# A change to a kernel

A Trainium2 kernel in raw Bass. Each change is traced through the code before it is run; then its result is given, and at the end why.

## The inputs

From the reference program:

~~~python
kernel_name = 'mk_conv_attn_hybrid_d2_conv_nchw128_r4_a0959e'
~~~

The reference program's inputs, by name, type and shape:

~~~text
x: float32 [32, 32, 16, 25]
L0_conv_A_learned: float32 [25, 25]
L0_conv_A_flat: float32 [25, 25]
L0_conv_A_intra: float32 [25, 25]
L0_conv_A_inter: float32 [25, 25]
L0_conv_Wgc: float32 [32, 32]
L0_conv_bn_gc: float32 [4, 32]
L0_conv_Wb1: float32 [8, 32]
L0_conv_bn_b1: float32 [4, 8]
L0_conv_Wt1: float32 [8, 8, 5]
L0_conv_bn_t1: float32 [4, 8]
L0_conv_Wb2: float32 [8, 32]
L0_conv_bn_b2: float32 [4, 8]
L0_conv_Wt2: float32 [8, 8, 5]
L0_conv_bn_t2: float32 [4, 8]
L0_conv_Wb3: float32 [8, 32]
L0_conv_bn_b3: float32 [4, 8]
L0_conv_bn_p3: float32 [4, 8]
L0_conv_Wb4: float32 [8, 32]
L0_conv_bn_b4: float32 [4, 8]
L1_attn_rotation_params: float32 [1024]
L1_attn_entangle_params: float32 [1024]
L1_attn_Wq: float32 [32, 32]
L1_attn_Wk: float32 [32, 32]
L1_attn_Wv: float32 [32, 32]
L1_ffn_W: float32 [32, 32]
L1_ffn_V: float32 [32, 32]
L1_ffn_gamma: float32 [32]
L1_ffn_beta: float32 [32]
~~~

## The kernel

This version passes the check below. Parts that the changes do not touch are left out, as marked.

~~~python
from contextlib import ExitStack
import numpy as np
import concourse.bass as bass
from concourse import mybir
F32 = mybir.dt.float32
BF16 = mybir.dt.bfloat16
I32 = mybir.dt.int32
ALU = mybir.AluOpType
ACT = mybir.ActivationFunctionType
B, C, T, V = 32, 32, 16, 25
N = T * V
NB = 4
G = B // NB
PAIRS = G // 2
P = NB * C
BR, CB, K = 4, C // 4, 5
CH = C // 2
TT, MT = 4, 100
OUTER = (-2, -1, 1, 2)
PAD = 4 * V
EPS = 1e-5
L = 10
NC = N // L
PLACES = 8
ROOM = 4
SKIP = 2
FILL = 256
FILLS_FIRST = 10
COLS = G * NC
CHAINS = ((0, 3), (3, 6), (6, 8))
WIDE = 3 * NC
FULL = N // P
TAIL = N - FULL * P
TILES = NB * FULL + 1
UNITS = FULL + 1
PROB = TILES * N
RB = 8
EP = 3
TWO_ONES = float(np.frombuffer(np.uint32(0x3F803F80).tobytes(), np.float32)[0])
ARENA = 13300
MEET = (2.0 ** -18) ** 2
COLUMNS = {}
def _place(at, *entries):
    for name, width in entries:
        COLUMNS[name] = (at, width)
        at += width
    return at
LATE_W = _place(0, ("center", P), ("mean", P), ("wT", P), ("w", P), ("vT", P), ("avg4", P), ("tail_ones", P),
                ("mix", P), ("branch", P), ("taps", 2 * P), ("middle", P), ("rotT", P), ("wqT", P), ("entT", P),
                ("wkT", P), ("wvT", P), ("sel", C))
ALL_W = _place(LATE_W, ("al", MT), ("alT", MT), ("intraT", MT), ("interT", MT), ("flatT", MT), ("ident", P),
               ("bn_g", 3), ("bn_b", 3), ("bn_m", 3), ("bn_v", 3), ("keep", 3), ("pass", 3), ("not_first", 1),
               ("third", 1), ("gamma", 1), ("beta", 1), ("eps", 1), ("ones", C))
def build(nc, x_tok, x, consts, out):
    with ExitStack() as ctx:
        def sb(name, shape, dt=F32):
            return ctx.enter_context(nc.sbuf_tensor(name, shape, dt))
        def sem(name):
            return ctx.enter_context(nc.semaphore(name))
        cst = sb("cst", [P, ALL_W])
        def c_(name, rows=P):
            o, w = COLUMNS[name]
            return cst[0:rows, o:o + w]
        t0 = sb("t0", [P, G, N])
        vst = sb("vst", [P, G, TILES, C])
# ... lines 66 to 77 left out
        de = nc.dram_tensor("de", [PAIRS, P, N], BF16, kind="Internal").ap()
        scaled = nc.dram_tensor("scaled", [G, P, N], F32, kind="Internal").ap()
        prep = sb("prep", [P, 2 * P + 5 * MT])
        small = sb("small", [P, 64])
        stat = sb("stat", [P, G, 6])
        wc = sb("wc", [P, P])
        flag = sb("flag", [1, 1], I32)
        ps = ctx.enter_context(nc.psum_tensor("ps", [P, 8, 512], F32))
        sq = [sb(f"sq{h}", [P, N])[:, :] for h in range(2)]
        aq = prep[:, 0:2 * P].rearrange("p (k n) -> p k n", k=2)
        mlo = prep[0:MT, 2 * P:2 * P + 2 * MT].rearrange("p (k n) -> p k n", k=2)
        t2, ia, dd = (prep[0:MT, 2 * P + n * MT:2 * P + n * MT + MT] for n in (2, 3, 4))
        cut = [0]
        def piece(width, dt=F32):
            a = arena[:, cut[0]:cut[0] + width]
            cut[0] += width
            return a if dt == F32 else a.bitcast(dt)
        xks = piece(2 * TT * P).rearrange("p (g n) -> p g n", g=2)
        xk = [xks[:, h, :] for h in range(2)]
        y0 = [piece(N) for _ in range(2)]
        y4 = [piece(N) for _ in range(2)]
        zp = [piece(N + 2 * PAD) for _ in range(2)]
        tap_in = [[piece(N) for _ in range(2)] for _ in range(2)]
        mx, ts = y0, y4
        at_1 = max(cut[0], PROB)
        cut[0] = at_1
# ... lines 104 to 116 left out
        def col(n, w=1, rows=P):
            return small[0:rows, n:n + w]
        rowsum, dmax, dln, dcol = (col(n, 1, MT) for n in range(4))
        bn_ln, bn_r, bn_s, bn_ms, bn_h = (col(4 + 3 * n, 3) for n in range(5))
        bn_s2, bn_h2 = col(19, 3), col(22, 3)
        mv, tot, nvar, lnv, rsv, scl, shf, okc, shf_first = (
            col(25, 2), col(27, 2), *(col(n) for n in range(29, 36)))
        S_GC, S_Z, S_POST = 0, 1, 2
        plain_ready = sem("plain_ready")
        early_in, late_in, x_tok_in, x_in, e_out, sums_out, sums_in, out_done = (
            sem(n) for n in ("early_in", "late_in", "x_tok_in", "x_in", "e_out", "sums_out", "sums_in", "out_done"))
        e_in = [sem(f"e_in{i}") for i in range(PAIRS)]
        zeroed, abs_done, dve_c, act_c, pe_c, mlo_ready, prep_done, bn_ready, rows_ready, w2_made, w2_ready = (
            sem(n) for n in ("zeroed", "abs_done", "dve_c", "act_c", "pe_c", "mlo_ready", "prep_done", "bn_ready",
                             "rows_ready", "w2_made", "w2_ready"))
        (v_mixed, y0_ready, mixed, y_ready, branched, zp_ready, mx_ready, u_ready, u_act, pooled, tapped, ts_ready,
         t0_ready) = (
            sem(n) for n in ("v_mixed", "y0_ready", "mixed", "y_ready", "branched", "zp_ready", "mx_ready",
                             "u_ready", "u_act", "pooled", "tapped", "ts_ready", "t0_ready"))
        (centered, sq_ready, var_done, ln_ready, rstd_ready, xl_ready, kq_done, k1_ready, q1_ready,
         k_squared, q_copied, v_done, v_ready, vt_ready, e_done, es_ready, e_step, e_ready) = (
# ... lines 138 to 140 left out
        (s_done, st_done, e1_done, et_done, p_ready, pv_done, us_ready, spread_done, w2_done, rden_ready, nrm_ready, t1_ready) = (
            sem(n) for n in ("s_done", "st_done", "e1_done", "et_done", "p_ready", "pv_done", "us_ready", "spread_done", "w2_done",
                             "rden_ready", "nrm_ready", "t1_ready"))
        wc_done, wc_ready, centered2, cen_ready, sq2_ready, var2_done, ln2_ready, rs2_ready, wx_done, u2_ready, stat_ready = (
            sem(n) for n in ("wc_done", "wc_ready", "centered2", "cen_ready", "sq2_ready", "var2_done", "ln2_ready", "rs2_ready",
                             "wx_done", "u2_ready", "stat_ready"))
        log_ready = sem("log_ready")
        bn_c, bn_pe, bn_act, primed, cmp_c, cmp_pe, flag_ok, added = (
            sem(n) for n in ("bn_c", "bn_pe", "bn_act", "primed", "cmp_c", "cmp_pe", "flag_ok", "added"))
        start_ok = [sem(f"start_ok{h}") for h in range(len(CHAINS))]
        seeded = [sem(f"seeded{h}") for h in range(len(CHAINS))]
        pre = [sem(f"pre{h}") for h in range(len(CHAINS))]
        y_ok = [sem(f"y_ok{h}") for h in range(len(CHAINS))]
        E_LOADS = 2 * NB
        WARM_FIRST, WARM = 10, 2
        PRIMED = ROOM * WIDE
        PRIME_ORDER = (0, 2, 4, 1, 3, 5)
        FILL_BANK, SMALL_BANK = 6, 7
        LAST_STEP_ADDS = L - 1 + len(CHAINS)
        def by_step(t, s):
            return t[:, :, :].rearrange("p g (c s) -> p s (g c)", s=L)[:, bass.ds(s, 1), :].rearrange("p o n -> p (o n)")
        TAIL_BANK, PV_BANK, SUM_BANK, NORM_BANK = 4, 5, 6, 7
        LAST_W2, LAST_WX, LAST_NORM = {G - 2: 0, G - 1: 1}, {G - 3: 3, G - 2: 0, G - 1: 5}, {G - 2: 2, G - 1: 4}
        def place(sweep, s):
            return s - SKIP - 1 if sweep == 0 else s % PLACES
        def step_slot(h, p, steps=1):
            width = (CHAINS[h][1] - CHAINS[h][0]) * NC
            return ps[:, 2 * h + p // ROOM, width * (p % ROOM):width * (p % ROOM + steps)]
        def seed_count(sweep, s):
            return s // ROOM + (PLACES // ROOM + 1) * sweep if sweep else (s - SKIP - 1) // ROOM + 1
        def y_part(h, s):
            return yb[:, s, CHAINS[h][0]:CHAINS[h][1], :].rearrange("p g c -> p (g c)")
        def apart(eng):
            eng.wait_ge(early_in, 16)
        ACT_TAPS = (2, 3)
        def tap_input(par, j, k):
            o = PAD + V * OUTER[k] * (j + 1)
            return tap_in[par][j][C * k:C * k + C, :], zp[par][C * j:C * j + C, o:o + N]
        def at(t, g):
            return t[:, bass.ds(g, 1), :].rearrange("p o n -> p (o n)")
        block = ctx.enter_context(nc.Block())
        @block.sync
        def _(sp):
            sp.dma_start(cst[:, LATE_W:], consts[:, LATE_W:]).then_inc(early_in, 16)
            def load_tokens(i):
                sp.dma_start(xks[0:MT], x_tok[2 * i:2 * i + 2].rearrange("g p n -> p g n")).then_inc(x_tok_in, 16)
            def store_entropies(i):
                sp.wait_ge(e_ready, i + 1)
                sp.dma_start(de[i], ep[:, 2, :]).then_inc(e_out, 16)
            def spread_entropies(i, n):
                sp.wait_ge(e_out, 16 * (i + 1))
                dst = (ek, eq)[n]
                for b in range(NB):
                    sp.dma_start(
                        dst[C * b + EP * n:C * b + EP * n + EP, 2 * i:2 * i + 2, :],
                        de[i].rearrange("(g m r) n -> r g m n", g=2, m=2)[
                            RB * b:RB * b + EP, :, n, :]).then_inc(e_in[i], 16)
            load_tokens(0)
            sp.dma_start(cst[:, 0:LATE_W], consts[:, 0:LATE_W]).then_inc(late_in, 16)
# ... lines 200 to 207 left out
            def spread_sums(g):
                sp.wait_ge(us_ready, g + 1)
                sp.dma_start(scaled[g], us[g % 2][:, :]).then_inc(sums_out, 16)
                sp.wait_ge(sums_out, 16 * (g + 1))
                if g > 0:
                    sp.wait_ge(rden_ready, g)
                for b in range(NB):
                    sp.dma_start(sums[C * b:C * b + C, :],
                                 scaled[g, C * b + C - 1:C * b + C, :].partition_broadcast(C)).then_inc(sums_in, 16)
# ... lines 217 to 222 left out
            def store_output(sums):
                for h, (lo, hi) in enumerate(CHAINS):
                    sp.wait_ge(added, LAST_STEP_ADDS * (sums - 1) + L + h)
                    sp.dma_start(out[lo:hi].rearrange("g p n -> p g n"), outs[:, lo:hi, :]).then_inc(out_done, 16)
                sp.wait_ge(out_done, 16 * len(CHAINS) * sums)
            store_output(1)
            sp.wait_ge(flag_ok, 1)
# ... lines 230 to 232 left out
        def _(pool):
# ... lines 234 to 236 left out
            for n, (t, v) in enumerate(fills):
                if n:
                    pool.wait_ge(zeroed, n)
                nc.gpsimd.memset(t, v).then_inc(zeroed, 1)
            pool.wait_ge(zeroed, len(fills))
            pool.wait_ge(early_in, 16)
            def square_parts(i):
                a, b, f = (ep[:, s, :] for s in range(3))
                pool.wait_ge(es_ready, 2 * i + 2)
                if i:
                    pool.wait_ge(e_out, 16 * i)
                nc.gpsimd.tensor_tensor(a, es, c_("not_first").to_broadcast([P, N]), ALU.mult).then_inc(e_step, 1)
                pool.wait_ge(e_step, 3 * i + 1)
                nc.gpsimd.tensor_tensor(es, es, a, ALU.add).then_inc(e_step, 1)
                pool.wait_ge(e_step, 3 * i + 2)
                nc.gpsimd.tensor_tensor(b, es, c_("third").to_broadcast([P, N]), ALU.mult).then_inc(e_step, 1)
                pool.wait_ge(e_step, 3 * i + 3)
                nc.gpsimd.tensor_tensor(f, es, b, ALU.add).then_inc(e_ready, 1)
            def tail_values(g):
                pool.wait_ge(v_ready, g + 1)
                nc.gpsimd.tensor_tensor(
                    vt[:, g, :].rearrange("p (b c) -> p b c", b=NB),
                    vst[:, g, TILES - 1:TILES, :].to_broadcast([P, NB, C]),
                    c_("tail_ones").rearrange("p (b c) -> p b c", b=NB), ALU.mult).then_inc(vt_ready, 1)
# ... lines 261 to 265 left out
        def _(act):
            nc.scalar.preload_act_table_set("natural_log_exp_and_others")
            act.wait_ge(early_in, 16)
            nc.scalar.activation(dd, c_("al", MT), ACT.Abs, accum_out=rowsum)
            nc.scalar.activation(t2, c_("alT", MT), ACT.Abs).then_inc(abs_done, 1)
            nc.scalar.activation(bn_ln, c_("bn_v"), ACT.Ln, bias=c_("eps")).then_inc(act_c, 1)
            act.wait_ge(act_c, 1)
            nc.scalar.activation(bn_r, bn_ln, ACT.Exp, scale=-0.5).then_inc(act_c, 1)
            act.wait_ge(dve_c, 1)
            nc.scalar.activation(dln, dmax, ACT.Ln).then_inc(act_c, 1)
            act.wait_ge(act_c, 3)
            nc.scalar.activation(dcol, dln, ACT.Exp, scale=-0.5).then_inc(act_c, 1)
            act.wait_ge(bn_ready, 1)
            def y_relu(i):
                for par in range(2):
                    act.wait_ge(mixed, 2 * i + par + 1)
                    nc.scalar.activation(y4[par], ps[:, 2 * par + 1, 0:N], ACT.Relu, bias=bn_h2[:, S_GC:S_GC + 1],
                                         scale=bn_s2[:, S_GC:S_GC + 1]).then_inc(y_ready, 1)
            def z_part(par, lo, hi, f):
                return nc.scalar.activation(zp[par][lo:hi, PAD:PAD + N], ps[lo:hi, 2 * par, 0:N], f,
                                            bias=bn_h2[lo:hi, S_Z:S_Z + 1], scale=bn_s2[lo:hi, S_Z:S_Z + 1])
            def branches(i):
                for par in range(2):
                    act.wait_ge(branched, 2 * i + par + 1)
                    z_part(par, 0, 96, ACT.Relu).then_inc(zp_ready, 1)
                for par in range(2):
                    act.wait_ge(zp_ready, 2 * i + par + 1)
                    for k in ACT_TAPS:
                        last = nc.scalar.copy(*tap_input(par, 1, k))
                    last.then_inc(u_act, 1)
                    z_part(par, 96, P, ACT.Identity).then_inc(plain_ready, 1)
            def t_relu(i):
                for par in range(2):
                    g = 2 * i + par
                    act.wait_ge(ts_ready, g + 1)
                    nc.scalar.activation(at(t0, g), ts[par], ACT.Relu,
                                         bias=bn_h2[:, S_POST:S_POST + 1]).then_inc(t0_ready, 1)
            def squares(i):
                for par in range(2):
                    act.wait_ge(centered, 2 * i + par + 1)
                    nc.scalar.activation(sq[par], ps[:, 4 + 2 * par, 0:N], ACT.Square).then_inc(sq_ready, 1)
            def inverse_roots(i):
                for par in range(2):
                    act.wait_ge(var_done, 2 * i + par + 1)
                    nc.scalar.activation(rstd[par], ps[:, 5 + 2 * par, 0:N], ACT.Ln,
                                         bias=c_("eps")).then_inc(ln_ready, 1)
                for par in range(2):
                    act.wait_ge(ln_ready, 2 * i + par + 1)
                    nc.scalar.activation(rstd[par], rstd[par], ACT.Exp, scale=-0.5).then_inc(rstd_ready, 1)
            def kq_copies(i):
                for par in range(2):
                    g = 2 * i + par
                    act.wait_ge(kq_done, g + 1)
                    for dst, s, n, ready in ((kf, sqk, 4, k1_ready), (qf, sqq, 5, q1_ready)):
                        nc.scalar.copy(dst[:, g, :], ps[:, n + 2 * par, 0:N])
                        nc.scalar.activation(s[par], ps[:, n + 2 * par, 0:N], ACT.Square).then_inc(ready, 1)
            def v_copy(g, bank):
                act.wait_ge(v_done, g + 1)
                nc.scalar.copy(vst[:, g, :, 0:C - 1],
                               ps[:, bank, 0:TILES * C].rearrange("p (t c) -> p t c", c=C)[:, :, 0:C - 1]).then_inc(
                                   v_ready, 1)
            def v_copies(i):
                for par in range(2):
                    v_copy(2 * i + par, 2 * par)
            def e_copy(i, par):
                act.wait_ge(e_done, 2 * i + par + 1)
                if i:
                    act.wait_ge(e_ready, i)
                lo, hi = 2 * C * par, 2 * C * (par + 1)
                nc.scalar.copy(es[lo:hi], ps[lo:hi, 5 + 2 * par, 0:N]).then_inc(es_ready, 1)
            def e_copies(i):
                for par in range(2):
                    e_copy(i, par)
            def kq_squares(i):
                for par in range(2):
                    g = 2 * i + par
                    act.wait_ge(kq_done, g + 1)
                    nc.scalar.activation(sqk[par], ps[:, 4 + 2 * par, 0:N], ACT.Square).then_inc(k_squared, 1)
                    act.wait_ge(q_copied, par + 1)
                    nc.scalar.activation(sqq[par], ps[:, 5 + 2 * par, 0:N], ACT.Square).then_inc(q1_ready, 1)
# ... lines 346 to 357 left out
            def inner(g, q):
                act.wait_ge(s_done, FULL * g + q + 1)
                nc.scalar.activation(prob[g % 2][:, NB * q:NB * q + NB, :], ps[:, 0:NB, 0:N], ACT.Exp,
                                     scale=2.0).then_inc(e1_done, 1)
            def inner_tail(g):
                act.wait_ge(st_done, g + 1)
                nc.scalar.activation(prob[g % 2][:, TILES - 1, :], ps[:, TAIL_BANK, 0:N], ACT.Exp,
                                     scale=2.0).then_inc(et_done, 1)
            def outer(g, q):
                act.wait_ge(e1_done, FULL * g + q + 1)
                p = prob[g % 2][:, NB * q:NB * q + NB, :]
                nc.scalar.activation(p, p, ACT.Exp).then_inc(p_ready, 1)
            def outer_tail(g):
                act.wait_ge(et_done, g + 1)
                p = prob[g % 2][:, TILES - 1, :]
                nc.scalar.activation(p, p, ACT.Exp).then_inc(p_ready, 1)
            def norm2(g, step):
# ... lines 375 to 380 left out
                elif step == 1:
# ... lines 382 to 386 left out
                    nc.scalar.activation(roots_of.get(g, rs2), ps[:, bank, 0:N], ACT.Ln, bias=c_("eps")).then_inc(ln2_ready, 1)
                else:
                    act.wait_ge(ln2_ready, g + 1)
                    nc.scalar.activation(roots_of.get(g, rs2), roots_of.get(g, rs2), ACT.Exp, scale=-0.5).then_inc(rs2_ready, 1)
            def last_reciprocals(g):
                act.wait_ge(spread_done, g - G + 3)
                act.wait_ge(nrm_ready, g)
                nc.scalar.activation(rden, ps[:, SUM_BANK, 0:N], ACT.Ln).then_inc(log_ready, 1)
                act.wait_ge(log_ready, g - G + 3)
                nc.scalar.activation(rden, rden, ACT.Exp, scale=-1.0).then_inc(rden_ready, 1)
# ... lines 397 to 439 left out
            def step(h, sweep, s):
                nc.scalar.activation(y_part(h, s + 1), step_slot(h, place(sweep, s)), ACT.Sigmoid).then_inc(y_ok[h], 1)
            def steps(base):
                for s in range(L):
                    for h in range(len(CHAINS)):
                        act.wait_ge(pre[h], base + s)
                        step(h, 1, s)
# ... lines 447 to 450 left out
            for s in range(SKIP + 1, L):
                for h in range(len(CHAINS)):
                    act.wait_ge(pre[h], s - SKIP)
                    step(h, 0, s)
# ... lines 455 to 461 left out
        def _(dve):
            count = [0]
            def link(ins, s=dve_c, c=count):
                c[0] += 1
                ins.then_inc(s, 1)
                dve.wait_ge(s, c[0])
            dve.wait_ge(early_in, 16)
            dve.wait_ge(abs_done, 1)
            link(nc.vector.tensor_scalar(dmax, rowsum, 1e-6, None, ALU.max))
            dve.wait_ge(act_c, 4)
            link(nc.vector.tensor_scalar(dd, c_("ident", MT)[:, 0:MT], dcol, None, ALU.mult))
            link(nc.vector.tensor_tensor(bn_s, bn_r, c_("bn_g"), ALU.mult))
            link(nc.vector.tensor_tensor(bn_ms, bn_s, c_("bn_m"), ALU.mult))
            link(nc.vector.tensor_tensor(bn_h, c_("bn_b"), bn_ms, ALU.subtract))
            dve.wait_ge(pe_c, 1)
            link(nc.vector.scalar_tensor_tensor(out=ia, in0=ps[0:MT, 2, 0:MT], scalar=dcol,
                                                in1=c_("ident", MT)[:, 0:MT], op0=ALU.mult, op1=ALU.add))
            link(nc.vector.tensor_tensor(bn_h2, bn_h, c_("keep"), ALU.mult))
            link(nc.vector.tensor_tensor(bn_s, bn_s, c_("keep"), ALU.mult))
            link(nc.vector.tensor_tensor(bn_s2, bn_s, c_("pass"), ALU.add))
            dve.sem_inc(bn_ready, 1)
            dve.wait_ge(pe_c, 3)
            nc.vector.tensor_copy(mlo[:, 0, :], ps[0:MT, 2, 0:MT])
            link(nc.vector.tensor_copy(t2, ps[0:MT, 3, 0:MT]))
            dve.wait_ge(pe_c, 4)
            nc.vector.tensor_copy(mlo[:, 1, :], ps[0:MT, 0, 0:MT]).then_inc(mlo_ready, 1)
            dve.wait_ge(zeroed, 4)
            def y_copy(i):
                for par in range(2):
                    dve.wait_ge(v_mixed, 2 * i + par + 1)
                    nc.vector.tensor_copy(y0[par], ps[:, 2 * par, 0:N]).then_inc(y0_ready, 1)
            def tap_inputs(i):
                for par in range(2):
                    g = 2 * i + par
                    z = zp[par]
                    dve.wait_ge(zp_ready, g + 1)
                    nc.vector.tensor_tensor(mx[par][64:96, :], z[64:96, PAD - V:PAD - V + N],
                                            z[64:96, PAD + V:PAD + V + N], ALU.max).then_inc(mx_ready, 1)
                    for j in range(2):
                        for k in range(len(OUTER)):
                            if j == 0 or k not in ACT_TAPS:
                                last = nc.vector.tensor_copy(*tap_input(par, j, k))
                        last.then_inc(u_ready, 1)
                    dve.wait_ge(mx_ready, g + 1)
                    mid = z[64:96, PAD:PAD + N]
                    nc.vector.tensor_tensor(mid, mid, mx[par][64:96, :], ALU.max).then_inc(pooled, 1)
            def add_x(i):
                for par in range(2):
                    dve.wait_ge(tapped, 2 * i + par + 1)
                    nc.vector.scalar_tensor_tensor(out=ts[par], in0=ps[:, 2 * par + 1, 0:N],
                                                   scalar=bn_s2[:, S_POST:S_POST + 1], in1=at(t0, 2 * i + par),
                                                   op0=ALU.mult, op1=ALU.add).then_inc(ts_ready, 1)
            def norm(i):
                for par in range(2):
                    g = 2 * i + par
                    dve.wait_ge(rstd_ready, g + 1)
                    nc.vector.tensor_tensor(xl[par], ps[:, 4 + 2 * par, 0:N], rstd[par],
                                            ALU.mult).then_inc(xl_ready, 1)
            y_copy(0)
            dve.wait_ge(pe_c, 6)
            nc.vector.tensor_copy(aq[:, 0, :], ps[:, 6, 0:P])
            nc.vector.tensor_copy(aq[:, 1, :], ps[:, 7, 0:P]).then_inc(prep_done, 1)
            tap_inputs(0)
            dve.wait_ge(wc_done, 1)
            nc.vector.tensor_copy(wc[:, :], ps[:, 5, 0:P]).then_inc(wc_ready, 1)
            dve.wait_ge(x_in, 16)
            add_x(0)
            nc.vector.tensor_copy(
                last_row[:, :].rearrange("p (b c) -> p b c", b=NB),
                c_("ident").rearrange("p (b c) -> p b c", b=NB)[:, :, C - 1:C].to_broadcast([P, NB, C])).then_inc(
                    rows_ready, 1)
            dve.wait_ge(rows_ready, 1)
            nc.vector.tensor_tensor(rest[:, :], c_("ident"), last_row[:, :], ALU.subtract).then_inc(rows_ready, 1)
            for i in range(PAIRS - 1):
                y_copy(i + 1)
                norm(i)
                tap_inputs(i + 1)
                add_x(i + 1)
            norm(PAIRS - 1)
            for par in range(2):
                dve.wait_ge(kq_done, G - 1 + par)
                nc.vector.tensor_copy(qf[:, G - 2 + par, :], ps[:, 5 + 2 * par, 0:N]).then_inc(q_copied, 1)
                dve.wait_ge(k_squared, par + 1)
                nc.vector.tensor_copy(kf[:, G - 2 + par, :], ps[:, 4 + 2 * par, 0:N]).then_inc(k1_ready, 1)
            for par in range(2):
                dve.wait_ge(v_done, G - 1 + par)
                nc.vector.tensor_copy(vst[:, G - 2 + par, :, 0:C - 1],
                                      ps[:, 4 + 2 * par, 0:TILES * C].rearrange("p (t c) -> p t c", c=C)[
                                          :, :, 0:C - 1]).then_inc(v_ready, 1)
            dve.wait_ge(w2_made, 1)
            nc.vector.tensor_copy(w2[:, :], ps[:, SUM_BANK, 0:P]).then_inc(w2_ready, 1)
            def unscaled(g):
                dve.wait_ge(pv_done, g + 1)
                if g > 1:
                    dve.wait_ge(w2_done, g - 1)
                    dve.wait_ge(sums_out, 16 * (g - 1))
                nc.vector.tensor_copy(us[g % 2][:, :], ps[:, PV_BANK, 0:N]).then_inc(us_ready, 1)
            def reciprocals(g):
                if g > 0:
                    dve.wait_ge(nrm_ready, g)
                dve.wait_ge(sums_in, 16 * NB * (g + 1))
                nc.vector.reciprocal(rden, sums[:, :]).then_inc(rden_ready, 1)
            def squares2(g):
                dve.wait_ge(centered2, g + 1)
                if g > 0:
                    dve.wait_ge(var2_done, g)
                nc.vector.tensor_copy(sq2, ps[:, NORM_BANK, 0:N]).then_inc(cen_ready, 1)
                dve.wait_ge(cen_ready, g + 1)
                nc.vector.tensor_tensor(sq2, sq2, sq2, ALU.mult).then_inc(sq2_ready, 1)
            def quotient(g):
                bank = LAST_W2.get(g, SUM_BANK)
                dve.wait_ge(w2_done, g + 1)
                dve.wait_ge(rden_ready, g + 1)
                if g > 0:
                    dve.wait_ge(t1_ready, g)
                nc.vector.tensor_tensor(nrm, ps[:, bank, 0:N], rden, ALU.mult).then_inc(nrm_ready, 1)
            def residual(g):
                dve.wait_ge(nrm_ready, g + 1)
                nc.vector.tensor_tensor(at(t0, g), at(t0, g), nrm, ALU.add).then_inc(t1_ready, 1)
            def project2(g):
                bank = LAST_WX.get(g, NORM_BANK)
                dve.wait_ge(wx_done, g + 1)
                dve.wait_ge(rs2_ready, g + 1)
                nc.vector.tensor_tensor(ul[:, :, g, :],
                                        ps[:, bank, 0:N].rearrange("p (c s) -> p s c", s=L),
                                        roots_of.get(g, rs2).rearrange("p (c s) -> p s c", s=L), ALU.mult).then_inc(u2_ready, 1)
            def stats(g):
                dve.wait_ge(u2_ready, g + 1)
                nc.vector.bn_stats(stat[:, g, :], ul[:, :, g, :]).then_inc(stat_ready, 1)
# ... lines 591 to 612 left out
            def blink(ins):
                link(ins, bn_c, bc)
# ... lines 615 to 630 left out
            def seed(h, sweep, lo, hi):
                nc.vector.tensor_scalar(step_slot(h, place(sweep, lo), hi - lo).rearrange("p (s n) -> p s n", s=hi - lo),
                                        ul[:, lo:hi, CHAINS[h][0]:CHAINS[h][1], :].rearrange("p s g c -> p s (g c)"),
                                        scl, shf, ALU.mult, ALU.add).then_inc(seeded[h], 1)
            def chain(h, base):
                lo, hi = CHAINS[h]
                dve.wait_ge(y_ok[h], base)
                nc.vector.tensor_copy(yb[:, 0, lo:hi, 1:NC], yb[:, L, lo:hi, 0:NC - 1]).then_inc(start_ok[h], 1)
            FIRST = ((SKIP + 1, SKIP + 1 + ROOM), (SKIP + 1 + ROOM, L))
            LATER = ((0, ROOM), (ROOM, 2 * ROOM))
            for lo, hi in FIRST:
                for h in range(len(CHAINS)):
                    dve.wait_ge(primed, 1 + PRIME_ORDER.index(2 * h + place(0, lo) // ROOM))
                    seed(h, 0, lo, hi)
            for h in range(len(CHAINS)):
                dve.wait_ge(y_ok[h], ROOM + 1)
                seed(h, 1, *LATER[0])
            for h in range(len(CHAINS)):
                chain(h, L - SKIP)
            nc.vector.tensor_copy(ys, yb[:, L, :, :]).then_inc(cmp_c, 1)
            for h in range(len(CHAINS)):
                seed(h, 1, *LATER[1])
            def last_seeds(base):
                for h in range(len(CHAINS)):
                    dve.wait_ge(y_ok[h], base + ROOM)
                    seed(h, 1, PLACES, L)
            def add_residual(base, seeding=False):
                for j in range(L - 1):
                    if seeding and j == ROOM:
                        last_seeds(base)
                    for h in range(len(CHAINS)):
                        dve.wait_ge(y_ok[h], base + j + 1)
                    nc.vector.tensor_tensor(by_step(outs, j), by_step(t0, j),
# ... lines 664 to 680 left out
            with dve.If(dve.value_load(flag[0:1, 0:1], min_val=0, max_val=1) != 0):
                with dve.Fori(0, NC - 1) as k:
                    for h in range(len(CHAINS)):
                        chain(h, 2 * L - SKIP + L * k)
                        for lo, hi in LATER:
                            seed(h, 1, lo, hi)
                    last_seeds(2 * L - SKIP + L * k)
                for h in range(len(CHAINS)):
                    dve.wait_ge(y_ok[h], 2 * L - SKIP + L * (NC - 1))
                dve.wait_ge(out_done, 16 * len(CHAINS))
                add_residual(2 * L - SKIP + L * (NC - 2))
        @block.tensor
        def _(pe):
            mm_ = nc.tensor.matmul
            def warm():
                mm_(ps[0:PAD, 4, 0:PAD], zp[0][:, 0:PAD], zp[0][:, 0:PAD], start=True, stop=True)
            pe.wait_ge(zeroed, 1)
            for _ in range(WARM_FIRST):
                warm()
            pe.wait_ge(dve_c, 2)
            mm_(ps[0:MT, 2, 0:MT], t2, dd, start=True, stop=True).then_inc(pe_c, 1)
            for _ in range(WARM):
                warm()
            pe.wait_ge(dve_c, 6)
            mm_(ps[0:MT, 2, 0:MT], c_("intraT", MT), ia, start=True, stop=True).then_inc(pe_c, 1)
            mm_(ps[0:MT, 3, 0:MT], c_("interT", MT), ia, start=True, stop=True).then_inc(pe_c, 1)
            for _ in range(WARM):
                warm()
            pe.wait_ge(dve_c, 10)
            mm_(ps[0:MT, 0, 0:MT], c_("flatT", MT), t2, start=True, stop=True).then_inc(pe_c, 1)
            for _ in range(WARM):
                warm()
            pe.wait_ge(mlo_ready, 1)
            def mix_v(i):
                pe.wait_ge(x_tok_in, 16 * i + 16)
                for par in range(2):
                    if i > 0:
                        pe.wait_ge(plain_ready, 2 * i + par - 1)
                    if i > 1:
                        pe.wait_ge(v_ready, 2 * i + par - 3)
                    for tt in range(TT):
                        for h in range(2):
                            o = P * tt + NB * CH * h
                            last = mm_(ps[NB * CH * h:NB * CH * (h + 1), 2 * par, MT * tt:MT * tt + MT],
                                       xk[par][0:MT, o:o + NB * CH], mlo[:, h, :], start=True, stop=True,
                                       skip_group_check=True)
                    last.then_inc(v_mixed, 1)
            def mix_c(i):
                for par in range(2):
                    pe.wait_ge(y0_ready, 2 * i + par + 1)
                    if i > 0:
                        pe.wait_ge(ts_ready, 2 * i + par - 1)
                    mm_(ps[:, 2 * par + 1, 0:N], c_("mix"), y0[par], start=True, stop=True).then_inc(mixed, 1)
            def branches(i):
                for par in range(2):
                    pe.wait_ge(y_ready, 2 * i + par + 1)
                    mm_(ps[:, 2 * par, 0:N], c_("branch"), y4[par], start=True, stop=True).then_inc(branched, 1)
            def taps(i, pars=(0, 1)):
                for par in pars:
                    o = COLUMNS["taps"][0]
                    for j in range(2):
                        pe.wait_ge(u_ready, 2 * (2 * i + par) + j + 1)
                        if j:
                            pe.wait_ge(u_act, 2 * i + par + 1)
                        mm_(ps[:, 2 * par + 1, 0:N], cst[:, o + P * j:o + P * j + P], tap_in[par][j],
                            start=(j == 0), stop=False)
                    pe.wait_ge(pooled, 2 * i + par + 1)
                    pe.wait_ge(plain_ready, 2 * i + par + 1)
                    mm_(ps[:, 2 * par + 1, 0:N], c_("middle"), zp[par][:, PAD:PAD + N],
                        start=False, stop=True).then_inc(tapped, 1)
            def center(i):
                for par in range(2):
                    g = 2 * i + par
                    pe.wait_ge(t0_ready, g + 1)
                    if i > 0:
                        pe.wait_ge(k1_ready, g - 1)
                    mm_(ps[:, 4 + 2 * par, 0:N], c_("center"), at(t0, g), start=True, stop=True).then_inc(centered, 1)
            def variance(i):
                for par in range(2):
                    g = 2 * i + par
                    pe.wait_ge(sq_ready, g + 1)
                    if i > 0:
                        pe.wait_ge(es_ready, g - 1)
                    mm_(ps[:, 5 + 2 * par, 0:N], c_("mean"), sq[par], start=True, stop=True).then_inc(var_done, 1)
            def project_kq(i):
                for par in range(2):
                    pe.wait_ge(xl_ready, 2 * i + par + 1)
                    mm_(ps[:, 4 + 2 * par, 0:N], aq[:, 1, :], xl[par], start=True, stop=True)
                    mm_(ps[:, 5 + 2 * par, 0:N], aq[:, 0, :], xl[par], start=True, stop=True).then_inc(kq_done, 1)
            def value_products(g, bank):
                for k in range(FULL):
                    mm_(ps[:, bank, P * k:P * k + P], xl[g % 2][:, P * k:P * k + P], c_("ident"),
                        start=True, stop=True, skip_group_check=True)
                for b in range(NB):
                    last = mm_(ps[C * b:C * b + C, bank, P * FULL:P * FULL + C], xl[g % 2][:, N - C:N],
                               c_("ident")[:, C * b:C * b + C], start=True, stop=True, skip_group_check=True)
                last.then_inc(v_done, 1)
            def values_early(i, par):
                pe.wait_ge(plain_ready, 2 * (i + 1) + par + 1)
                value_products(2 * i + par, 2 * par)
            def entropies(i):
                pe.wait_ge(q1_ready, 2 * i + 2)
                for par in range(2):
                    for n, s in enumerate((sqk, sqq)):
                        o = 2 * C * par + C * n
                        last = mm_(ps[o:o + C, 5 + 2 * par, 0:N], c_("sel"), s[par], start=True, stop=True,
                                   skip_group_check=True)
                    last.then_inc(e_done, 1)
            def project_v(i):
                for par in range(2):
                    g = 2 * i + par
                    pe.wait_ge(k1_ready, g + 1)
                    value_products(g, 4 + 2 * par)
                    pe.wait_ge(q1_ready, g + 1)
                    for n, s in enumerate((sqk, sqq)):
                        o = 2 * C * par + C * n
                        last = mm_(ps[o:o + C, 5 + 2 * par, 0:N], c_("sel"), s[par], start=True, stop=True,
                                   skip_group_check=True)
                    last.then_inc(e_done, 1)
            mix_v(0)
            pe.wait_ge(late_in, 16)
            mix_c(0)
            mm_(ps[:, 6, 0:P], c_("rotT"), c_("wqT"), start=True, stop=True).then_inc(pe_c, 1)
            mm_(ps[:, 7, 0:P], c_("entT"), c_("wkT"), start=True, stop=True).then_inc(pe_c, 1)
            mm_(ps[:, 5, 0:P], c_("center"), c_("wT"), start=True, stop=True).then_inc(wc_done, 1)
            branches(0)
            pe.wait_ge(prep_done, 1)
            taps(0)
            for i in range(PAIRS - 1):
                mix_v(i + 1)
                center(i)
                mix_c(i + 1)
                variance(i)
                branches(i + 1)
                project_kq(i)
                for par in range(2):
                    values_early(i, par)
                    taps(i + 1, (par,))
                entropies(i)
            def scores(g, q):
                if q == 0:
                    pe.wait_ge(k1_ready, g + 1)
                    pe.wait_ge(q1_ready, g + 1)
                    pe.wait_ge(e_in[g // 2], 16 * E_LOADS)
                if FULL * g + q:
                    pe.wait_ge(e1_done, FULL * g + q)
                for b in range(NB):
                    mm_(ps[:, b, 0:N], kf[C * b:C * b + C, g, P * q:P * q + P], qf[C * b:C * b + C, g, :],
                        start=True, stop=False)
                for b in range(NB):
                    r = slice(C * b, C * b + 2 * EP)
                    last = mm_(ps[:, b, 0:N], ek[r, g, P * q:P * q + P], eq[r, g, :], start=False, stop=True)
                last.then_inc(s_done, 1)
            def tail_scores(g):
                if g > 0:
                    pe.wait_ge(et_done, g)
                for b in range(NB):
                    o = slice(C * b, C * b + C)
                    mm_(ps[o, TAIL_BANK, 0:N], kf[o, g, N - C:N], qf[o, g, :], start=True, stop=False,
                        skip_group_check=True)
                for b in range(NB):
                    r = slice(C * b, C * b + 2 * EP)
                    last = mm_(ps[C * b:C * b + C, TAIL_BANK, 0:N], ek[r, g, N - C:N], eq[r, g, :], start=False,
                               stop=True, skip_group_check=True)
                last.then_inc(st_done, 1)
            def products(g, k):
                if k == 0 and g > 0:
                    pe.wait_ge(us_ready, g)
                pe.wait_ge(p_ready, UNITS * g + k + 1)
                for b in range(NB):
                    mm_(ps[C * b:C * b + C, PV_BANK, 0:N], vst[:, g, NB * k + b, :], prob[g % 2][:, NB * k + b, :],
                        start=(k == 0), stop=False, skip_group_check=True)
            def tail_products(g):
                pe.wait_ge(vt_ready, g + 1)
                pe.wait_ge(p_ready, UNITS * (g + 1))
                mm_(ps[:, PV_BANK, 0:N], vt[:, g, :], prob[g % 2][:, TILES - 1, :], start=False, stop=True,
                    skip_group_check=True).then_inc(pv_done, 1)
            def spread_sums(g):
                pe.wait_ge(us_ready, g + 1)
                pe.wait_ge(nrm_ready, G - 2)
                if g == G - 1:
                    pe.wait_ge(rden_ready, G - 1)
                mm_(ps[:, SUM_BANK, 0:N], last_row[:, :], us[g % 2][:, :], start=True, stop=True).then_inc(spread_done, 1)
            def mix_values(g):
                if g == 0:
                    pe.wait_ge(w2_ready, 1)
                elif g < G - 2:
                    pe.wait_ge(nrm_ready, g)
                pe.wait_ge(us_ready, g + 1)
                mm_(ps[:, LAST_W2.get(g, SUM_BANK), 0:N], w2[:, :], us[g % 2][:, :], start=True,
                    stop=True).then_inc(w2_done, 1)
            def center2(g):
                bank = LAST_NORM.get(g, NORM_BANK)
                pe.wait_ge(t1_ready, g + 1)
                if g > 0 and bank == NORM_BANK:
                    pe.wait_ge(u2_ready, g)
                mm_(ps[:, bank, 0:N], c_("center"), t0[:, g, :], start=True, stop=True).then_inc(centered2, 1)
            def variance2(g):
                bank = LAST_NORM.get(g, NORM_BANK)
                pe.wait_ge(sq2_ready, g + 1)
                mm_(ps[:, bank, 0:N], c_("mean"), squares_of.get(g, sq2), start=True, stop=True).then_inc(var2_done, 1)
            def project2(g):
                bank = LAST_WX.get(g, NORM_BANK)
                if bank == NORM_BANK:
                    pe.wait_ge(ln2_ready, g + 1)
                elif g == G - 2:
                    pe.wait_ge(nrm_ready, G - 1)
                mm_(ps[:, bank, 0:N], wc[:, :], t0[:, g, :], start=True, stop=True).then_inc(wx_done, 1)
            center(PAIRS - 1)
            scores(0, 0)
            variance(PAIRS - 1)
# ... lines 892 to 901 left out
            products(0, 0)
            pe.wait_ge(wc_ready, 1)
            for g in range(1, G):
                scores(g, 1)
# ... lines 906 to 939 left out
            def prime(bank):
                mm_(ps[:, bank, 0:PRIMED], ek[:, 0, 0:P], ek[:, 0:2, :].rearrange("p b n -> p (b n)")[:, 0:PRIMED],
                    start=True, stop=True).then_inc(primed, 1)
            def fill():
                mm_(ps[:, FILL_BANK, 0:FILL], ek[:, 0, 0:P], ek[:, 0, 0:FILL], start=True, stop=True)
# ... lines 945 to 951 left out
            def step(h, sweep, s):
                mm_(step_slot(h, place(sweep, s)), c_("vT"), y_part(h, s), start=False, stop=True,
                    skip_group_check=True).then_inc(pre[h], 1)
            def steps(sweep):
                for s in range(L):
                    for h in range(len(CHAINS)):
                        pe.wait_ge(seeded[h], seed_count(1, s) + (PLACES // ROOM + 1) * (sweep - 1))
                        if s == 0:
                            pe.wait_ge(start_ok[h], sweep)
                        else:
                            pe.wait_ge(y_ok[h], L * sweep - SKIP + s)
                        step(h, 1, s)
            for s in range(SKIP + 1, L):
                for h in range(len(CHAINS)):
                    pe.wait_ge(seeded[h], seed_count(0, s))
                    pe.wait_ge(y_ok[h], s - SKIP)
# ... lines 968 to 975 left out
def _blocks(a, n):
    r, c = a.shape
    m = np.zeros((n * r, n * c), a.dtype)
    for k in range(n):
        m[k * r:k * r + r, k * c:k * c + c] = a
    return m
def _constants(i):
    f = np.float32
    m = np.zeros((P, ALL_W), f)
    def put(name, a):
        o, w = COLUMNS[name]
        a = np.asarray(a)
        assert a.shape[1] == w, name
        m[0:a.shape[0], o:o + w] = a
# ... lines 990 to 994 left out
    bn[:, :, 0] = np.tile(i["L0_conv_bn_gc"], (1, NB))
    for j, name in enumerate(("bn_b1", "bn_b2", "bn_b3", "bn_b4")):
        bn[:, C * j:C * j + C, 1] = np.tile(i["L0_conv_" + name], (1, NB))
# ... lines 998 to 1009 left out
    put("gamma", np.tile(i["L1_ffn_gamma"], NB)[:, None])
    put("beta", np.tile(i["L1_ffn_beta"], NB)[:, None])
# ... lines 1012 to 1014 left out
    put("tail_ones", in_tail * _blocks(np.ones((C, C), f), NB))
    mix = np.zeros((2, NB, CH, NB, C), f)
    branch = np.zeros((P, BR, NB, CB), f)
    taps = np.zeros((len(OUTER), NB, CB, 2, NB, BR, CB), f)
    middle = np.zeros((BR, NB, CB, NB, BR, CB), f)
    for b in range(NB):
        mix[:, b, :, b] = i["L0_conv_Wgc"].T.reshape(2, CH, C)
        for j in range(BR):
            branch[C * b:C * b + C, j, b] = i[f"L0_conv_Wb{j + 1}"].T
        for j, name in enumerate(("Wt1", "Wt2")):
            w = i["L0_conv_" + name]
            for k, d in enumerate(OUTER):
                taps[k, b, :, j, b, j] = w[:, :, K // 2 + d].T
            middle[j, b, :, b, j] = w[:, :, K // 2].T
# ... lines 1029 to 1035 left out
    put("mean", _blocks(mean, NB))
    put("center", _blocks(np.eye(C, dtype=f) - mean, NB))
    put("rotT", _blocks(i["L1_attn_rotation_params"].reshape(C, C).T, NB))
    put("entT", _blocks(i["L1_attn_entangle_params"].reshape(C, C).T, NB))
    put("wqT", _blocks(i["L1_attn_Wq"].T, NB))
    put("wkT", _blocks(i["L1_attn_Wk"].T, NB))
    put("wvT", _blocks(i["L1_attn_Wv"].T, NB))
    put("sel", _blocks(np.full((C, RB), -0.5, f), NB))
    put("wT", _blocks(i["L1_ffn_W"].T, NB))
    put("w", _blocks(i["L1_ffn_W"], NB))
    put("vT", _blocks(i["L1_ffn_V"].T, NB))
    put("avg4", np.tile(np.eye(C, dtype=f) / NB, (NB, NB)))
    return m
def kernel(**inputs):
    import concourse.bacc as bacc
    from concourse.bass_utils import run_bass_kernel_spmd
    i = {k: np.asarray(v) for k, v in inputs.items()}
    x = i["x"]
    by_token = x.reshape(G, NB, 2, CH, TT, MT).transpose(0, 5, 4, 2, 1, 3)
    arrays = {"x_tok": np.ascontiguousarray(by_token).reshape(G, MT, TT * P), "x": np.ascontiguousarray(x).reshape(G, P, N),
              "consts": _constants(i)}
    nc = bacc.Bacc("TRN2", target_bir_lowering=False, num_devices=1)
    args = [nc.dram_tensor(k, a.shape, F32, kind="ExternalInput").ap() for k, a in arrays.items()]
    out = nc.dram_tensor("out", (G, P, N), F32, kind="ExternalOutput").ap()
    build(nc, *args, out)
    got = run_bass_kernel_spmd(nc, [arrays], core_ids=[0]).results[0]["out"]
    return got.reshape(B, C, T, V)
~~~

## The check

Each version is built for the chip and then run in the instruction-level simulator with its race detector on. The run must end, and the outputs must be finite and agree with the reference within bounds. A version can fail by a data race, a semaphore race, a deadlock, NaN or inf, wrong values, a read of memory that it has not written, or a refusal by the build. The simulator fills memory that was never written with NaN and refuses most reads of bytes that still belong to an earlier tile. The race detector takes semaphore waits and drains, with what follows from them, as order. Queue order serves between TensorE's matmuls and transposes, except in the row-tile case below; on another engine it does not order a compute instruction's write after an earlier compute instruction's read, whatever the distance. It also counts as data races, when nothing orders them, two engines on one PSUM bank and 32-partition quadrant, reads included; two matmuls from different row tiles of one tiling mode into one bank and quadrant; and two Pool instructions in which different Q7 cores both read or both write the same 16 partitions, the cores being counted from each operand's start partition. A wait on an engine's compute instruction covers its earlier compute instructions. Most reads of SBUF or PSUM bytes last written under another tensor's name are refused, padding included.

## Change 1, to the kernel above

~~~diff
--- before.py
+++ after.py
@@ -173,6 +173,11 @@
         def apart(eng):
             eng.wait_ge(early_in, 16)
         ACT_TAPS = (2, 3)
+        FIRST_ACT_TAPS = ((1, 2, 3), (0, 1, 2, 3))
+        def act_taps(i, par):
+            return FIRST_ACT_TAPS[par] if i == 0 else ACT_TAPS
+        def mixed_bank(i, par):
+            return 5 + 2 * par if i == 1 else 2 * par
         def tap_input(par, j, k):
             o = PAD + V * OUTER[k] * (j + 1)
             return tap_in[par][j][C * k:C * k + C, :], zp[par][C * j:C * j + C, o:o + N]
@@ -290,7 +295,7 @@
                     z_part(par, 0, 96, ACT.Relu).then_inc(zp_ready, 1)
                 for par in range(2):
                     act.wait_ge(zp_ready, 2 * i + par + 1)
-                    for k in ACT_TAPS:
+                    for k in act_taps(i, par):
                         last = nc.scalar.copy(*tap_input(par, 1, k))
                     last.then_inc(u_act, 1)
                     z_part(par, 96, P, ACT.Identity).then_inc(plain_ready, 1)
@@ -489,7 +494,7 @@
             def y_copy(i):
                 for par in range(2):
                     dve.wait_ge(v_mixed, 2 * i + par + 1)
-                    nc.vector.tensor_copy(y0[par], ps[:, 2 * par, 0:N]).then_inc(y0_ready, 1)
+                    nc.vector.tensor_copy(y0[par], ps[:, mixed_bank(i, par), 0:N]).then_inc(y0_ready, 1)
             def tap_inputs(i):
                 for par in range(2):
                     g = 2 * i + par
@@ -497,11 +502,13 @@
                     dve.wait_ge(zp_ready, g + 1)
                     nc.vector.tensor_tensor(mx[par][64:96, :], z[64:96, PAD - V:PAD - V + N],
                                             z[64:96, PAD + V:PAD + V + N], ALU.max).then_inc(mx_ready, 1)
-                    for j in range(2):
-                        for k in range(len(OUTER)):
-                            if j == 0 or k not in ACT_TAPS:
-                                last = nc.vector.tensor_copy(*tap_input(par, j, k))
-                        last.then_inc(u_ready, 1)
+                    mine = [[tap_input(par, j, k) for k in range(len(OUTER)) if j == 0 or k not in act_taps(i, par)]
+                            for j in range(2)]
+                    for stack in mine:
+                        for dst, src in stack:
+                            last = nc.vector.tensor_copy(dst, src)
+                        if stack:
+                            last.then_inc(u_ready, 1 if mine[1] else 2)
                     dve.wait_ge(mx_ready, g + 1)
                     mid = z[64:96, PAD:PAD + N]
                     nc.vector.tensor_tensor(mid, mid, mx[par][64:96, :], ALU.max).then_inc(pooled, 1)
@@ -519,13 +526,14 @@
                                             ALU.mult).then_inc(xl_ready, 1)
             y_copy(0)
             dve.wait_ge(pe_c, 6)
-            nc.vector.tensor_copy(aq[:, 0, :], ps[:, 6, 0:P])
-            nc.vector.tensor_copy(aq[:, 1, :], ps[:, 7, 0:P]).then_inc(prep_done, 1)
+            nc.vector.tensor_copy(aq[:, 0, :], ps[:, 4, 0:P])
+            nc.vector.tensor_copy(aq[:, 1, :], ps[:, 4, P:2 * P]).then_inc(prep_done, 1)
             tap_inputs(0)
             dve.wait_ge(wc_done, 1)
-            nc.vector.tensor_copy(wc[:, :], ps[:, 5, 0:P]).then_inc(wc_ready, 1)
+            nc.vector.tensor_copy(wc[:, :], ps[:, 4, 2 * P:3 * P]).then_inc(wc_ready, 1)
             dve.wait_ge(x_in, 16)
             add_x(0)
+            y_copy(1)
             nc.vector.tensor_copy(
                 last_row[:, :].rearrange("p (b c) -> p b c", b=NB),
                 c_("ident").rearrange("p (b c) -> p b c", b=NB)[:, :, C - 1:C].to_broadcast([P, NB, C])).then_inc(
@@ -533,7 +541,8 @@
             dve.wait_ge(rows_ready, 1)
             nc.vector.tensor_tensor(rest[:, :], c_("ident"), last_row[:, :], ALU.subtract).then_inc(rows_ready, 1)
             for i in range(PAIRS - 1):
-                y_copy(i + 1)
+                if i:
+                    y_copy(i + 1)
                 norm(i)
                 tap_inputs(i + 1)
                 add_x(i + 1)
@@ -714,14 +723,14 @@
             def mix_v(i):
                 pe.wait_ge(x_tok_in, 16 * i + 16)
                 for par in range(2):
-                    if i > 0:
+                    if i > 1:
                         pe.wait_ge(plain_ready, 2 * i + par - 1)
                     if i > 1:
                         pe.wait_ge(v_ready, 2 * i + par - 3)
                     for tt in range(TT):
                         for h in range(2):
                             o = P * tt + NB * CH * h
-                            last = mm_(ps[NB * CH * h:NB * CH * (h + 1), 2 * par, MT * tt:MT * tt + MT],
+                            last = mm_(ps[NB * CH * h:NB * CH * (h + 1), mixed_bank(i, par), MT * tt:MT * tt + MT],
                                        xk[par][0:MT, o:o + NB * CH], mlo[:, h, :], start=True, stop=True,
                                        skip_group_check=True)
                     last.then_inc(v_mixed, 1)
@@ -734,6 +743,8 @@
             def branches(i):
                 for par in range(2):
                     pe.wait_ge(y_ready, 2 * i + par + 1)
+                    if i == 1:
+                        pe.wait_ge(plain_ready, par + 1)
                     mm_(ps[:, 2 * par, 0:N], c_("branch"), y4[par], start=True, stop=True).then_inc(branched, 1)
             def taps(i, pars=(0, 1)):
                 for par in pars:
@@ -754,6 +765,8 @@
                     pe.wait_ge(t0_ready, g + 1)
                     if i > 0:
                         pe.wait_ge(k1_ready, g - 1)
+                    else:
+                        pe.wait_ge(wc_ready, 1)
                     mm_(ps[:, 4 + 2 * par, 0:N], c_("center"), at(t0, g), start=True, stop=True).then_inc(centered, 1)
             def variance(i):
                 for par in range(2):
@@ -761,6 +774,8 @@
                     pe.wait_ge(sq_ready, g + 1)
                     if i > 0:
                         pe.wait_ge(es_ready, g - 1)
+                    else:
+                        pe.wait_ge(y0_ready, 2 + par + 1)
                     mm_(ps[:, 5 + 2 * par, 0:N], c_("mean"), sq[par], start=True, stop=True).then_inc(var_done, 1)
             def project_kq(i):
                 for par in range(2):
@@ -800,14 +815,19 @@
             mix_v(0)
             pe.wait_ge(late_in, 16)
             mix_c(0)
-            mm_(ps[:, 6, 0:P], c_("rotT"), c_("wqT"), start=True, stop=True).then_inc(pe_c, 1)
-            mm_(ps[:, 7, 0:P], c_("entT"), c_("wkT"), start=True, stop=True).then_inc(pe_c, 1)
-            mm_(ps[:, 5, 0:P], c_("center"), c_("wT"), start=True, stop=True).then_inc(wc_done, 1)
+            mm_(ps[:, 4, 0:P], c_("rotT"), c_("wqT"), start=True, stop=True,
+                skip_group_check=True).then_inc(pe_c, 1)
+            mm_(ps[:, 4, P:2 * P], c_("entT"), c_("wkT"), start=True, stop=True,
+                skip_group_check=True).then_inc(pe_c, 1)
+            mm_(ps[:, 4, 2 * P:3 * P], c_("center"), c_("wT"), start=True, stop=True,
+                skip_group_check=True).then_inc(wc_done, 1)
             branches(0)
+            mix_v(1)
             pe.wait_ge(prep_done, 1)
             taps(0)
             for i in range(PAIRS - 1):
-                mix_v(i + 1)
+                if i:
+                    mix_v(i + 1)
                 center(i)
                 mix_c(i + 1)
                 variance(i)
~~~

### Trace

1. The diff in order.
 - Helpers: `FIRST_ACT_TAPS`, `act_taps`, and `mixed_bank` (pair 1 goes to banks 5 and 7, all other pairs to 0 and 2).
 - ACT `branches`: pair 0 copies taps 1,2,3 (par 0) and 0,1,2,3 (par 1) into `tap_in[par][1]`.
 - DVE `y_copy`: reads `mixed_bank`.
 - DVE `tap_inputs`: builds lists and increments `u_ready` by 1 or 2.
 - DVE setup: `aq` comes from bank 4 columns 0:128 and 128:256, `wc` from bank 4 columns 256:384. `y_copy(1)` moves up behind `add_x(0)`, and the loop skips it at i=0.
 - PE `mix_v`: the `plain_ready` wait now only applies for i>1; the output bank changes.
 - PE `branches(1)`: adds a `plain_ready` wait.
 - PE `center(0)`: adds `wc_ready`.
 - PE `variance(0)`: adds `y0_ready`.
 - PE setup: three weight products go to bank 4, and `mix_v(1)` moves ahead of `taps(0)`.

2. Counts of `u_ready`. For g=0, `mine[0]` has four copies and `mine[1]` has one (k=0), giving +1 and +1, total 2. For g=1, `mine[1]` is empty, so `mine[0]`'s last copy gives +2, total 4. For g=2, taps 0 and 1 remain in stack 1, giving 5 and 6. PE waits for `2 * (2 * i + par) + j + 1`: 1,2, then 3,4, then 5,6. Each is reached. For the j=1 operand PE also waits `u_act` at g+1, whose increment rides on ACT's last copy. At g=1 all four row blocks of `tap_in[1][1]` come from ACT before `u_act` reaches 2. No block is missed or written twice.

3. Does the shift of tap ownership leave an unordered write in pair 1? ACT writes block k=1 of `tap_in[0][1]` in pair 0 and DVE writes it in pair 1. PE's `taps(0)` waits `u_act` and signals `tapped`; DVE's `add_x(0)` waits `tapped` before `tap_inputs(1)`. That chain orders both ACT's write and PE's read before DVE's new write. The sources are zp rows 0:64, while DVE's in-place `mid` is rows 64:96, so they do not meet.

4. Can `y_copy(1)` overwrite `y0` too soon, given `mx, ts = y0, y4`? The last reader of `mx[par]` is the `pooled` instruction. PE waits `pooled` 1 and 2 before its `tapped` increments, and `add_x(0)` on DVE waits `tapped` 1 and 2 before `y_copy(1)`. `mix_c(0)` read `y0` earlier on PE and is covered by the same wait. Ordered.

5. Banks of `mix_v(1)`. It writes 5 and 7 with no wait on `plain_ready`. Banks 5 and 7 no longer hold weight products, and nothing printed before them uses these banks. DVE reads them after `v_mixed` 3 and 4. `variance(0)` writes bank 5 after `y0_ready` 3 and bank 7 after 4: `2 + par + 1`. Ordered. The refill of `xks` that `x_tok_in` 32 needs is in lines left out, so its own wait is not judged here.

6. Banks 0 and 2 in pair 1. ACT's `z_part(par, 96, P, ...)` for pair 0 still reads bank `2 * par`. `branches(1)` now waits `plain_ready` at par+1 (1 and 2), which covers that read and the earlier one. `mix_v(2)` waits `plain_ready` 3 and 4, which are pair 1's reads. It also waits `v_ready` 1 and 2. Closed.

7. Bank 4 between old and new users. `warm()` writes bank 4 on PE, and the three products follow on the same queue, so TensorE order serves. Widths: 3 × 128 = 384 fp32 columns, or 1536 bytes, within 2 KiB. Each product is its own complete group. The second `start=True` clears written bits over the bank, but the Trainium skill's PSUM page says the data stays, and nothing accumulates onto it. Values survive. `center(0)` par 0 writes bank 4 after `wc_ready` 1, and that covers DVE's earlier `aq` reads too.

8. Does DVE read bank 4 while PE still writes it? PE order is: product one, `pe_c` to 5; product two, `pe_c` to 6; then `mm_(ps[:, 4, 2 * P:3 * P], c_("center"), c_("wT"), ...)` with `wc_done`. The count checks: 1 after the first t2 product, 3 after intra and inter, 4 after `flatT`, so 6 belongs to product two. There is no wait between products two and three.

9. DVE side: `y_copy(0)` waits `v_mixed` 1 and 2, which are before `mix_c(0)`. Then `dve.wait_ge(pe_c, 6)`, then `tensor_copy(aq[:, 0, :], ps[:, 4, 0:P])` and the same for columns P:2P. The wait covers product two and earlier ones. Product three comes after it on PE, and DVE waits `wc_done` only behind `tap_inputs(0)`.

10. Could some reverse edge hold product three back until DVE has read? PE waits `prep_done` only after `branches(0)` and `mix_v(1)`, both behind product three. Could a forward edge reach the `aq` copies by another path? Nothing DVE waited on before them (`late_in`-free waits, `v_mixed`, `pe_c` 6) follows product three. So the write of bank 4 columns 256:384 on all four quadrants and DVE's reads of columns 0:256 of the same bank and quadrants are unordered both ways.

11. Disjoint columns do not help. The PSUM page of the Trainium skill states that a TensorE write and a VectorE read in one bank and quadrant collide even at disjoint columns, and the check counts this as a data race. Before the change the three products lay in banks 6, 7 and 5, so waiting for `pe_c` 6 was enough.

12. Deadlock: `mix_v(1)` before `prep_done` needs only `x_tok_in`. `branches(1)` needs `plain_ready` 1 and 2, supplied by ACT after pair 0's `zp_ready`. `variance(0)` needs `y0_ready` 3 and 4, reached from `tapped` 2, issued earlier on PE. No cycle appears in the printed lines.

13. Weighing: the single fault is the third weight product against the `aq` copies on bank 4, missing any ordering on every schedule and met early in the run. All other moved accesses close. The forecast is a data race report on PSUM bank 4.

Verdict before the run: it fails with a data race (chance of passing: 4 in 100).

### Result

The version failed with a data race.

~~~text
PsumBankConflict: PSUM bank conflict (core 0): DVE READ(ps) and the earlier PE WRITE(ps) both use PSUM bank 4, partitions 0-31, and nothing orders them: the earlier instruction is PE instruction #41 and engine DVE is only synchronized with PE instructions through #40.
Prior Instruction I-1451 :  PE Matmult out=[dt.float32@ps_set+2304:[[4096, 128], [1, 128]]] in=[dt.float32@cst_set+256:[[2891, 128], [1, 128]], dt.float32@cst_set:[[2891, 128], [1, 128]]] start_tensor_calc=True stop_tensor_calc=True tile_size=(128, 128) tile_position=(0, 0)  update:S[wc_done]++1
Current Instruction I-909 : DVE TensorCopy wait:S[pe_c]>=6 out=[dt.float32@prep_set:[[756, 128], [1, 128]]] in=[dt.float32@ps_set+2048:[[4096, 128], [1, 128]]] 
~~~

## Trying a fix

Step 10 found it: PE #41 is the `wc_done` product, at `ps_set+2304` (bank 4, column 256); the DVE copy from `ps_set+2048` waits only `pe_c` 6, PE #40. Moving the `wc_done` wait ahead of both `aq` copies supplies the order.

~~~diff
--- before.py
+++ after.py
@@ -526,9 +526,8 @@
                                             ALU.mult).then_inc(xl_ready, 1)
             y_copy(0)
-            dve.wait_ge(pe_c, 6)
+            dve.wait_ge(wc_done, 1)
             nc.vector.tensor_copy(aq[:, 0, :], ps[:, 4, 0:P])
             nc.vector.tensor_copy(aq[:, 1, :], ps[:, 4, P:2 * P]).then_inc(prep_done, 1)
             tap_inputs(0)
-            dve.wait_ge(wc_done, 1)
             nc.vector.tensor_copy(wc[:, :], ps[:, 4, 2 * P:3 * P]).then_inc(wc_ready, 1)
             dve.wait_ge(x_in, 16)
~~~

The `wc_done` wait covers all three products, because a wait on a PE instruction covers earlier ones; both `aq` copies and the `wc` copy then follow every bank 4 write. Product three precedes PE's `prep_done` wait, so no cycle arises. `center(0)` still waits `wc_ready`. The remaining risk is the token refill in left-out lines, which `mix_v(1)` now needs earlier, or a fault the first one hid. Chance of passing: 88 in 100.

The patched version passed the check.

The run confirms that the order was missing and shows no second fault in the simulator; the patched version was not run on a chip. The patch cures the fault and gives up the overlap of the `aq` copies with product three. The forecast's "follow every bank 4 write" is too wide: `center(0)` and others write the bank later, and `wc_ready` orders `center(0)`.

## Why change 1 failed

The deciding rule stands in the check's terms and in the Trainium skill's PSUM page: two engines may not use one bank and quadrant together without order, even at disjoint columns. Before the change, separate banks kept product three apart from the `aq` copies; the `pe_c` 6 wait ordered only the products that they read. On a chip the overlap is likely harmful: the page measures error 1004 and wrong read data for overlapping accesses. Not run.

The trace in hindsight. The forecast before change 1 was right. Steps 8 to 11 decided it, and they hold. Step 5 left the refill behind `x_tok_in` open, since it rests on left-out lines. The patched version, which differs only in waiting for `wc_done` instead of `pe_c` 6 before the `aq` copies and no longer before the `wc` copy, passed; that settles the doubt for the simulator, not for the chip.

To carry over. When PSUM results are packed into one shared bank, check that any two accesses by different engines to that bank and one quadrant of it are ordered, in either direction, even where their columns differ.
